# Start-up rescheduling of a fused adaLN attention and MoE kernel: row clears, the ones rows of the K operand, modulation rows and DRAM prefills

A Trainium2 kernel in raw Bass, reviewed for correctness before it was run.

## The reference

~~~python
import numpy as np
import jax
import jax.numpy as jnp
def _softmax(x, axis=-1):
    return jax.nn.softmax(x, axis=axis)
def _gelu(x):
    return jax.nn.gelu(x, approximate=True)
def _silu(x):
    return jax.nn.silu(x)
def _sigmoid(x):
    return jax.nn.sigmoid(x)
def _layernorm(x, axis=-1, eps=1e-05):
    m = jnp.mean(x, axis=axis, keepdims=True)
    v = jnp.var(x, axis=axis, keepdims=True)
    return (x - m) / jnp.sqrt(v + eps)
def _scatter_add(tgt, idx, src, axis=0):
    return tgt.at[idx].add(src)
def _segment_sum(src, seg, n):
    return jax.ops.segment_sum(src, seg, n)
kernel_name = 'mk_adaln_d1_jaxref_r8_9ca452'
def setup_inputs(seed: int=0):
    np.random.seed(seed)
    _w = jnp.asarray
    def _L0_attn_setup():
        import jax, jax.numpy as jnp
        import numpy as np
        B, T, C, H = (2, 256, 128, 16)
        D_K = C // H
        key = jax.random.key(seed)
        kx, kq, kk, kv, ko = jax.random.split(key, 5)
        std_qkv = (2.0 / (C + H * D_K)) ** 0.5
        std_o = (2.0 / (H * D_K + C)) ** 0.5
        return {'x': jax.random.normal(kx, (B, T, C), dtype=jnp.float32), 'Q': jax.random.normal(kq, (C, H, D_K), dtype=jnp.float32) * std_qkv, 'K': jax.random.normal(kk, (C, H, D_K), dtype=jnp.float32) * std_qkv, 'V': jax.random.normal(kv, (C, H, D_K), dtype=jnp.float32) * std_qkv, 'O': jax.random.normal(ko, (H * D_K, C), dtype=jnp.float32) * std_o}
    _L0_attn_in = _L0_attn_setup()
    def _L0_ffn_setup():
        import jax, jax.numpy as jnp
        import numpy as np
        E = 8
        K = 2
        CAP_FACTOR = 1.0
        key = jax.random.key(seed)
        ks = jax.random.split(key, 5)
        B, T, C, H = (4, 256, 128, 512)
        x = jax.random.normal(ks[0], (B, T, C), dtype=jnp.float32)
        Wr = jax.random.normal(ks[1], (C, E), dtype=jnp.float32) * 0.02
        br = jnp.zeros((E,), jnp.float32)
        W1 = jax.random.normal(ks[2], (E, C, H), dtype=jnp.float32) * 0.02
        b1 = jnp.zeros((E, H), jnp.float32)
        W2 = jax.random.normal(ks[3], (E, H, C), dtype=jnp.float32) * 0.02
        b2 = jnp.zeros((E, C), jnp.float32)
        return {'x': x, 'Wr': Wr, 'br': br, 'W1': W1, 'b1': b1, 'W2': W2, 'b2': b2}
    _L0_ffn_in = _L0_ffn_setup()
    _L0_c = _w((lambda *s: np.random.randn(*s).astype(np.float32) * 0.05)(8, 128))
    _L0_wmod = _w((lambda *s: np.random.randn(*s).astype(np.float32) * 0.05)(128, 6 * 128) * 128 ** (-0.5))
    _d = {'L0_attn_x': _L0_attn_in['x'], 'L0_attn_Q': _L0_attn_in['Q'], 'L0_attn_K': _L0_attn_in['K'], 'L0_attn_V': _L0_attn_in['V'], 'L0_attn_O': _L0_attn_in['O'], 'L0_ffn_Wr': _L0_ffn_in['Wr'], 'L0_ffn_br': _L0_ffn_in['br'], 'L0_ffn_W1': _L0_ffn_in['W1'], 'L0_ffn_b1': _L0_ffn_in['b1'], 'L0_ffn_W2': _L0_ffn_in['W2'], 'L0_ffn_b2': _L0_ffn_in['b2'], 'L0_c': _L0_c, 'L0_wmod': _L0_wmod}
    _x0 = _d['L0_attn_x']
    _d['L0_attn_x'] = jax.random.normal(jax.random.fold_in(jax.random.key(seed), 1), (8, 512, 128), dtype=_x0.dtype)
    del _x0
    return _d
def reference(L0_attn_x, L0_attn_Q, L0_attn_K, L0_attn_V, L0_attn_O, L0_ffn_Wr, L0_ffn_br, L0_ffn_W1, L0_ffn_b1, L0_ffn_W2, L0_ffn_b2, L0_c, L0_wmod):
    def _L0_attn_ref(x, Q, K, V, O):
        import jax, jax.numpy as jnp
        import numpy as np
        B, T, C, H = (2, 256, 128, 16)
        D_K = C // H
        d_k = Q.shape[-1]
        q = jnp.einsum('btc,chd->bhtd', x, Q)
        k = jnp.einsum('btc,chd->bhtd', x, K)
        v = jnp.einsum('btc,chd->bhtd', x, V)
        w = jnp.einsum('bhtd,bhzd->bhtz', q, k) * d_k ** 0.5
        t = w.shape[-1]
        mask = jnp.tril(jnp.ones((t, t), dtype=bool))
        w = jnp.where(mask, w, -jnp.inf)
        w = jax.nn.softmax(w, axis=-1)
        o = jnp.einsum('bhtz,bhzd->bhtd', w, v)
        b, h, tt, dk = o.shape
        o = jnp.transpose(o, (0, 2, 1, 3)).reshape(b, tt, h * dk)
        return jnp.einsum('bti,ic->btc', o, O)
    def _L0_ffn_ref(x, Wr, br, W1, b1, W2, b2):
        import jax, jax.numpy as jnp
        import numpy as np
        E = 8
        K = 2
        CAP_FACTOR = 1.0
        B, T, C = x.shape
        N = B * T
        xf = x.reshape(N, C)
        logits = xf @ Wr + br
        topv, topi = jax.lax.top_k(logits, K)
        gates = jax.nn.softmax(topv, axis=-1)
        rw = jnp.zeros((N, E), xf.dtype).at[jnp.arange(N)[:, None], topi].set(gates)
        cap = int(N * K / E * CAP_FACTOR)
        sel = jax.nn.one_hot(topi, E, dtype=jnp.int32).sum(1)
        rank = jnp.cumsum(sel, axis=0) - sel
        keep = (sel > 0) & (rank < cap)
        tok = jnp.broadcast_to(jnp.arange(N, dtype=jnp.int32)[:, None], (N, E))
        eid = jnp.broadcast_to(jnp.arange(E, dtype=jnp.int32)[None, :], (N, E))
        rank_c = jnp.where(keep, rank, cap)
        buf = jnp.full((E, cap), N, dtype=jnp.int32)
        buf = buf.at[eid, rank_c].set(tok, mode='drop')
        xpad = jnp.concatenate([xf, jnp.zeros((1, C), xf.dtype)], axis=0)
        xg = xpad[buf]
        h = jax.nn.gelu(jnp.einsum('ecd,edh->ech', xg, W1) + b1[:, None, :], approximate=False)
        out = jnp.einsum('ech,ehd->ecd', h, W2) + b2[:, None, :]
        rw_pad = jnp.concatenate([rw, jnp.zeros((1, E), rw.dtype)], axis=0)
        w = rw_pad[buf, jnp.arange(E, dtype=jnp.int32)[:, None]]
        weighted = out * w[..., None]
        final = jnp.zeros((N + 1, C), xf.dtype).at[buf.reshape(-1)].add(weighted.reshape(-1, C))
        return final[:N].reshape(B, T, C)
    x = L0_attn_x
    mod = (_silu(L0_c) @ L0_wmod).reshape(L0_c.shape[0], 6, 1, -1)
    sa, ca, ga, sb, cb, gb = (mod[:, 0], mod[:, 1], mod[:, 2], mod[:, 3], mod[:, 4], mod[:, 5])
    ga = (2 * (ga >= 0) - 1) * jnp.maximum(jnp.abs(ga), 0.25)
    gb = (2 * (gb >= 0) - 1) * jnp.maximum(jnp.abs(gb), 0.25)
    h = _layernorm(x, axis=-1) * (1 + ca) + sa
    x = x + ga * _L0_attn_ref(h, L0_attn_Q, L0_attn_K, L0_attn_V, L0_attn_O)
    h = _layernorm(x, axis=-1) * (1 + cb) + sb
    x = x + gb * _L0_ffn_ref(h, L0_ffn_Wr, L0_ffn_br, L0_ffn_W1, L0_ffn_b1, L0_ffn_W2, L0_ffn_b2)
    return x
_drawn_inputs = setup_inputs
def setup_inputs(seed=0):
    import zlib
    import numpy as np
    out = dict(_drawn_inputs(seed))
    spreads = {'L0_ffn_br': (0.0, 0.498), 'L0_ffn_b1': (0.0, 0.8), 'L0_ffn_b2': (0.0, 0.588)}
    factors = {'L0_ffn_Wr': 4.224, 'L0_ffn_W1': 7.452, 'L0_ffn_W2': 6.787}
    for name, (base, spread) in spreads.items():
        noise = np.random.default_rng([zlib.crc32(name.encode()), seed]).standard_normal(out[name].shape)
        drawn = base * np.exp(spread * noise) if base else spread * noise
        out[name] = jnp.asarray(drawn.astype(out[name].dtype))
    for name, factor in factors.items():
        out[name] = (out[name] * factor).astype(out[name].dtype)
    return out
~~~

## The kernel before

This version passed the check below.

Parts that the change does not touch are left out, as marked.

~~~python
from contextlib import ExitStack
import concourse.bass as bass
from concourse import mybir
F32 = mybir.dt.float32
BF16 = mybir.dt.bfloat16
U32 = mybir.dt.uint32
ALU = mybir.AluOpType
ACT = mybir.ActivationFunctionType
AX = mybir.AxisListType
P = 128
B, T, C, H = 8, 512, 128, 16
D = C // H
NT = T // P
N = B * T
E = 8
FF = 512
NF = FF // P
CAP = N * 2 // E
ROW = C + 2
FAR = 1.0e6
NEG = -3.0e38
EPS = 1e-5
SCALE = float(D) ** 0.5
HALVES = 2
HH = H // HALVES
ORDER = [0, 2, 4, 6, 1, 3, 5, 7]
PARTS = 3
QROWS = PARTS * D
SROWS = 96
MROW = 96
UNITS = ([(0, p, 1) for p in range(8)] + [(1, p, 1) for p in range(8)]
         + [(2, p, 2) for p in range(0, 8, 2)] + [(3, p, 4) for p in range(0, 8, 4)])
UH = len(UNITS)
UB = HALVES * UH
GROUPS = [range(0, 4), range(4, 8), range(8, 12), range(12, 16), range(16, 20), range(20, 22)]
GB = HALVES * len(GROUPS)
AT = {7: 0, 11: 1, 15: 2, 19: 3, 21: 4, 3: 5}
SRING = 3
PRING = UH // 2
# ... lines 40 to 49 left out
def adaln_moe_kernel(nc, x, wq, wk, wv, wo, wr, br, w1, b1, w2, b2, cT, wmod, out):
    ctx = ExitStack()
    with ctx:
        def sb(name, shape, dt=F32):
            return ctx.enter_context(nc.sbuf_tensor(name, shape, dt))
        def sem(name):
            return ctx.enter_context(nc.semaphore(name))
        qd = nc.dram_tensor("q_parts_dram", [QROWS, H, T], BF16).ap()
        kd = nc.dram_tensor("k_parts_dram", [5 * D, H, T], BF16).ap()
        modd = nc.dram_tensor("mod_dram", [B, 4 * C], F32).ap()
        slots = nc.dram_tensor("slots_dram", [E * CAP, ROW], F32).ap()
        picks = nc.dram_tensor("picks_dram", [2 * N, C], F32).ap()
# ... lines 62 to 150 left out
        ps = ctx.enter_context(nc.psum_tensor("ps", [P, 8, T], F32))
# ... lines 152 to 167 left out
        S = {n: sem(n) for n in names}
        two_in = [sem(f"two_in{b}") for b in range(B)]
        block = ctx.enter_context(nc.Block())
        def begun(b):
            return not isinstance(b, int) or 0 <= b < B
        def earlier(b, back=1):
            return not isinstance(b, int) or b >= back
        def timeline(eng, step):
            for t in range(-2, B + 2):
                step(t, t % 2)
        @block.sync
        def _(sp):
            sp.dma_start(xall[:, 0], x[0].rearrange("(j p) c -> p j c", p=P)).then_inc(S["x0_in"], 16)
            sp.dma_start(cT_sb[:, :], cT).then_inc(S["mod_w_in"], 16)
            sp.dma_start(wmod_sb, wmod).then_inc(S["mod_w_in"], 16)
            sp.dma_start(wq_sb[:, :], wq).then_inc(S["wqkv_in"], 16)
            sp.dma_start(wk_sb[:, :], wk).then_inc(S["wqkv_in"], 16)
            sp.dma_start(wv_sb[:, :], wv).then_inc(S["wqkv_in"], 16)
            sp.dma_start(xall[:, 1:B], x[1:B].rearrange("b (j p) c -> p b j c", p=P)).then_inc(S["x_in"], 16)
            sp.dma_start(wo_sb[:, :], wo).then_inc(S["wo_in"], 16)
            sp.dma_start(wr_sb[:, :], wr).then_inc(S["route_w_in"], 16)
            sp.dma_start(br_sb[:, :], br.partition_broadcast(P)).then_inc(S["route_w_in"], 16)
            sp.dma_start(b1_sb[:, :], b1).then_inc(S["b_in"], 16)
            sp.dma_start(b2_sb[:, :, :], b2.partition_broadcast(P)).then_inc(S["b_in"], 16)
            sp.wait_ge(S["mod_out"], 3)
            sp.dma_start(modd, mrow).then_inc(S["mod_stored"], 16)
            sp.wait_ge(S["mod_stored"], 16)
            sp.dma_start(modB[:, :, :], modd.partition_broadcast(P)).then_inc(S["modB_in"], 16)
            sp.wait_ge(S["consts"], 8)
            sp.dma_start(slots.rearrange("(p n) c -> p n c", p=P),
                         empty[:, None, :].to_broadcast([P, E * CAP // P, ROW])).then_inc(S["prefilled"], 16)
            sp.dma_start(picks.rearrange("(p n m) c -> p n (m c)", p=P, m=T // C),
                         zeros[:, None, :].to_broadcast([P, 2 * N // P // 4, T])).then_inc(S["prefilled"], 16)
            def load_rows(b, par, half):
                heads = slice(half * HH, (half + 1) * HH)
                done = S["half0_loaded" if half == 0 else "half1_loaded"]
                for j in range(PARTS):
                    r = slice(j * QROWS, (j + 1) * QROWS)
                    sp.dma_start(qrows[r, par, heads], qd[:, heads]).then_inc(done, 16)
                    sp.dma_start(krows[r, par, heads], kd[j * D:j * D + QROWS, heads]).then_inc(done, 16)
            def load_maxima(b, par, half):
                heads = slice(half * HH, (half + 1) * HH)
                sp.wait_ge(S["m_copied"], 2 * b + half + 1)
                for i in range(PARTS):
                    sp.dma_start(qrows[MROW + i:MROW + i + 1, par, heads],
                                 mT[i * HH:(i + 1) * HH, half]).then_inc(S[f"mrow{half}_in"], 16)
            def step(t, u):
                prep, att = t + 2, t
                if begun(att):
                    load_maxima(att, u, 1)
                if begun(prep):
                    if earlier(prep):
                        sp.wait_ge(S["half0_loaded"], 96 * prep)
                        sp.wait_ge(S["half1_loaded"], 96 * prep)
                    sp.wait_ge(S["q3"], prep + 1)
                    sp.dma_start(qd.rearrange("(a d) h t -> (d h) a t", a=PARTS), qpart[:, :, :])\
                      .then_inc(S["qk_stored"], 16)
                    sp.wait_ge(S["k3"], prep + 1)
                    sp.dma_start(kd[0:QROWS].rearrange("(a d) h t -> (d h) a t", a=PARTS), kpart[:, :, :])\
                      .then_inc(S["qk_stored"], 16)
                    sp.dma_start(kd[QROWS:5 * D].rearrange("(a d) h t -> (d h) a t", a=2), kpart[:, 0:2, :])\
                      .then_inc(S["qk_stored"], 16)
                    sp.wait_ge(S["qk_stored"], 48 * (prep + 1))
                    if not earlier(prep, 2):
                        sp.wait_ge(S[f"cleared{u}"], 1)
                    if begun(att):
                        sp.wait_ge(S["shifted"], UB * att + UH)
                    load_rows(prep, u, 0)
                if begun(t + 1):
                    load_maxima(t + 1, 1 - u, 0)
                if begun(prep):
                    if begun(att):
                        sp.wait_ge(S["shifted"], UB * att + UB)
                    load_rows(prep, u, 1)
            timeline(sp, step)
            def load_slots(n, q, e):
                if earlier(n, 2):
                    sp.wait_ge(S["slot_tr"], n - 1)
                    sp.wait_ge(S["dest_done"], n - 1)
                sp.dma_start(slotin[:, q % 2], slots[bass.ds(n * T, T), :].rearrange("(j p) c -> p j c", p=P))\
                  .then_inc(S[f"slot_in{q % 2}"], 16)
            def load_expert(e, par):
                if earlier(e, 2):
# ... lines 251 to 274 left out
        def _(pe):
# ... lines 276 to 282 left out
            mm(ps[0:B, M1, :], csilu[:, :], wmod_sb[:, 2 * C:6 * C], start=True, stop=True)\
                .then_inc(S["modrow_mm"], 1)
            pe.wait_ge(S["consts"], 8)
            pe.wait_ge(S["wqkv_in"], 48)
            pe.wait_ge(S["mod_T"], 2)
            pe.wait_ge(S["mod_row"], 1)
            def prepare(b, u, s):
                if s == 13:
# ... lines 291 to 310 left out
            def maxima_T(b, half):
                pe.wait_ge(S["n3"], 2 * b + half + 1)
                for j in range(NT):
                    last = nc.tensor.transpose(m1b[0:PARTS * HH, j * P:(j + 1) * P],
                                               mparts[:, half, j].rearrange("p a h -> p (a h)"), identb[:, :])
                last.then_inc(S["m_tr"], 1)
            def score(b, u, s):
# ... lines 318 to 320 left out
                if s % UH == 0:
                    pe.wait_ge(S[f"half{half}_loaded"], 96 * (b + 1))
                back, before = sbank_before(s)
                if not back or earlier(b):
                    pe.wait_ge(S["maxed"], UB * (b - back) + before + 1)
                bank = ps[:, SB_ + sbank(s), :]
                for i in range(nh):
                    h = half * HH + pos + i
                    mm(bank[:, i * w:(i + 1) * w], qrows[0:SROWS, u, h, qb * P:(qb + 1) * P],
                       krows[0:SROWS, u, h, 0:w], start=(i == 0), stop=False, skip_group_check=True)
                diag = bank[:, 0:nh * w].rearrange("p (n w) -> p n w", n=nh)[:, :, qb * P:w]
                mm(diag, identb[:, :], mask[:, 0:nh, :], start=False, stop=True,
                   skip_group_check=True).then_inc(S["scored"], 1)
            def shifted(b, u, s):
                half, (kind, pos, nh) = s // UH, UNITS[s % UH]
                w = width(kind)
                if s % UH == 0:
                    pe.wait_ge(S[f"mrow{half}_in"], 48 * (b + 1))
                if s >= 2 or earlier(b):
                    pe.wait_ge(S["expd"], UB * b + s - 1)
                bank = ps[:, TB + s % 2, :]
                for i in range(nh):
                    h = half * HH + pos + i
                    last = mm(bank[:, i * w:(i + 1) * w], krows[:, u, h, kind * P:(kind + 1) * P],
                              qrows[:, u, h, kind * P:T], start=True, stop=True)
                last.then_inc(S["shifted"], 1)
            def values(b, u, half, g):
                if g == 0:
                    if half == 0:
                        pe.wait_ge(S["v_placed"], b + 1)
                    if half or earlier(b):
                        pe.wait_ge(S["o_copied"], 2 * b + half)
                pe.wait_ge(S["masked"], UB * b + UH * half + GROUPS[g][-1] + 1)
                for v in GROUPS[g]:
                    kind, pos, nh = UNITS[v]
                    w = width(kind)
                    for i in range(nh):
                        grp, slt = (pos + i) % 4, (pos + i) // 4
                        head = half * HH + ORDER[pos + i]
                        last = mm(ps[32 * grp:32 * grp + 32, OB, kind * P:T], vpad[:, u, kind, head, :],
                                  prob[:, (half * UH + v) % PRING, i * w:(i + 1) * w],
                                  start=(kind == 0 and slt == 0), stop=(kind == 3 and slt == 1),
                                  skip_group_check=True)
                last.then_inc(S["pved"], 1)
# ... lines 365 to 502 left out
        def _(act):
# ... lines 504 to 506 left out
            act.wait_ge(S["modrow_mm"], 1)
            fn(mrow, ps[0:B, M1, :], ACT.Copy).then_inc(S["mod_row"], 1)
            act.wait_ge(S["mod_T"], 2)
            def prepare(b, u, s):
# ... lines 511 to 538 left out
            def copy_maxima(b, half):
                act.wait_ge(S["m_tr"], 2 * b + half + 1)
                if earlier(b):
                    act.wait_ge(S[f"mrow{half}_in"], 48 * b)
                fn(mT[:, half, :], m1b[0:PARTS * HH, 0:T], ACT.Copy).then_inc(S["m_copied"], 1)
            def exps(b, u, s):
                half, (kind, pos, nh) = s // UH, UNITS[s % UH]
# ... lines 546 to 592 left out
            def step(t, u):
                for s in range(UB):
# ... lines 595 to 598 left out
                    if begun(t - 2):
                        route(t - 2, u, s)
                    if s == 10 and begun(t):
                        copy_maxima(t, 1)
                    if s == 27 and begun(t):
                        copy_sums(t, 0)
                    if s == 32 and begun(t + 1):
                        copy_maxima(t + 1, 0)
                    if begun(t):
                        exps(t, u, s)
            timeline(act, step)
            def gelu(n, q, e):
                if not earlier(n):
                    act.wait_ge(S["b_in"], 32)
                if earlier(n, 2):
                    act.wait_ge(S["y_mm"], n - 1)
                for k in range(NF):
                    act.wait_ge(S["hid_mm"], NF * n + k + 1)
                    fn(hid[:, q % 2, k, :], ps[:, k, :], ACT.Gelu,
                       bias=b1_sb[:, bass.ds(NF * e + k, 1)]).then_inc(S["hid_done"], 1)
            for n in range(2 * E):
                gelu(n, n % 4, n // 2)
        @block.vector
        def _(dve):
            tt, ts, red = nc.vector.tensor_tensor, nc.vector.tensor_scalar, nc.vector.tensor_reduce
            stt, cp = nc.vector.scalar_tensor_tensor, nc.vector.tensor_copy
            dve.wait_ge(S["c_exp"], 1)
            ts(csig[:, :], csig[:, :], 1.0, None, ALU.add).then_inc(S["c_one"], 1)
            dve.wait_ge(S["c_one"], 1)
            nc.vector.reciprocal(csig[:, :], csig[:, :]).then_inc(S["c_rec"], 1)
            dve.wait_ge(S["c_rec"], 1)
            dve.wait_ge(S["mod_w_in"], 32)
            tt(csilu[:, :], csig[:, :], cT_sb[:, :], ALU.mult).then_inc(S["c_silu"], 1)
            dve.wait_ge(S["modT_mm"], 1)
            cp(saT[:, :], ps[:, M0, 0:B]).then_inc(S["mod_T"], 1)
            ts(caT[:, :], ps[:, M0, B:2 * B], 1.0, None, ALU.add).then_inc(S["mod_T"], 1)
            dve.wait_ge(S["mod_row"], 1)
            ts(msgn, mrow, 0.0, 2.0, ALU.is_ge, ALU.mult).then_inc(S["mod_sgn"], 1)
            dve.wait_ge(S["mod_sgn"], 1)
            ts(msgn, msgn, 1.0, None, ALU.subtract).then_inc(S["mod_sgn1"], 1)
            dve.wait_ge(S["mod_sgn1"], 1)
            for n, (a, z) in enumerate(((0, C), (3 * C, 4 * C))):
                tt(mrow[:, a:z], mrow[:, a:z], msgn[:, a:z], ALU.mult).then_inc(S["mod_abs"], 1)
                dve.wait_ge(S["mod_abs"], n + 1)
                ts(mrow[:, a:z], mrow[:, a:z], 0.25, None, ALU.max).then_inc(S["mod_max"], 1)
                dve.wait_ge(S["mod_max"], n + 1)
                tt(mrow[:, a:z], mrow[:, a:z], msgn[:, a:z], ALU.mult).then_inc(S["mod_out"], 1)
            ts(mrow[:, 2 * C:3 * C], mrow[:, 2 * C:3 * C], 1.0, None, ALU.add).then_inc(S["mod_out"], 1)
            nc.vector.memset(carry[:, :], 0.0).then_inc(S["carry0"], 1)
            dve.wait_ge(S["carry0"], 1)
            dve.wait_ge(S["consts_b"], 2)
            def prepare(b, u, s):
                if s == 0:
                    if isinstance(b, int) and b < 2:
                        dve.wait_ge(S["x_in" if b else "x0_in"], 16)
                    if earlier(b):
                        dve.wait_ge(S["s1_cen"], b)
                    red(l1s[:, 0, :], xall[:, b], AX.X, ALU.add).then_inc(S["s1_sum"], 1)
                if s == 2:
                    dve.wait_ge(S["s1_sum"], b + 1)
                    if earlier(b):
                        dve.wait_ge(S["s1_tr"], b)
                    stt(l1[:, :, :], l1s[:, 0, :].unsqueeze(2).to_broadcast([P, NT, C]), -1.0 / C, xall[:, b],
                        ALU.mult, ALU.add).then_inc(S["s1_cen"], 1)
                if s == 9:
                    dve.wait_ge(S["s1_rstd"], b + 1)
                    tt(l1[:, :, :], l1[:, :, :], l1s[:, 3, :].unsqueeze(2).to_broadcast([P, NT, C]), ALU.mult)\
                        .then_inc(S["s1_norm"], 1)
                for (z, z32, part, s1) in (("q", q32, qpart, 18), ("k", k32, kpart, 22)):
                    if s == s1:
                        dve.wait_ge(S[z + "1"], b + 1)
                        if earlier(b):
                            dve.wait_ge(S[z + "3"], b)
                        tt(z32[:, :], ps[:, M1, :], part[:, 0, :], ALU.subtract).then_inc(S[z + "r"], 1)
            def maximum(b, s):
                half, (kind, pos, nh) = s // UH, UNITS[s % UH]
                w = width(kind)
                dve.wait_ge(S["scored"], UB * b + s + 1)
                if s % UH == 0 and earlier(b):
                    dve.wait_ge(S["nr"], 2 * b + half - 1)
                red(negmax[:, half, NT - 1 - kind, pos:pos + nh],
                    ps[:, SB_ + sbank(s), 0:nh * w].rearrange("p (n w) -> p n w", n=nh),
                    AX.X, ALU.max, negate=True).then_inc(S["maxed"], 1)
            def split_maxima(b, half, n):
                z = 2 * b + half
# ... lines 684 to 690 left out
                if n == 1:
                    dve.wait_ge(S["n1"], z + 1)
                    tt(negrest[:, half], negmax[:, half], part(0), ALU.subtract).then_inc(S["nr"], 1)
                if n == 2:
                    dve.wait_ge(S["nr"], z + 1)
                    cp(part(1), negrest[:, half]).then_inc(S["n2"], 1)
                if n == 3:
                    dve.wait_ge(S["n2"], z + 1)
                    tt(part(2), negrest[:, half], part(1), ALU.subtract).then_inc(S["n3"], 1)
            def normalise(b, half, n):
                z = 2 * b + half
                sums = ps[:, M0, :].rearrange("p (x c) -> p x c", c=32)
                if n == 0:
                    dve.wait_ge(S["o_tr"], z + 1)
                    if earlier(b):
                        dve.wait_ge(S["o_norm"], 2 * z - 2)
                    nc.vector.reciprocal(rsum[:, half], sums[:, :, D:2 * D + 2:D + 1]).then_inc(S["o_rec"], 1)
                else:
                    dve.wait_ge(S["o_rec"], z + 1)
# ... lines 710 to 715 left out
                    tt(dst[:, :, :, D * i:D * i + D], src[:, :, :, (D + 1) * i:(D + 1) * i + D],
                       rs[:, :, :, i:i + 1].to_broadcast([P, NT, 4, D]), ALU.mult).then_inc(S["o_norm"], 1)
            def output(b, u, s):
                if s in (10, 11, 12):
# ... lines 720 to 724 left out
                if s == 24:
                    dve.wait_ge(S["x1_done"], b + 1)
                    if earlier(b):
                        dve.wait_ge(S["s2_cen"], b)
                    red(l2s[:, 0, :], xall[:, b], AX.X, ALU.add).then_inc(S["s2_sum"], 1)
                if s == 26:
                    dve.wait_ge(S["s2_sum"], b + 1)
                    if earlier(b):
                        dve.wait_ge(S["h2_a"], b)
                    stt(l2[:, :, :], l2s[:, 0, :].unsqueeze(2).to_broadcast([P, NT, C]), -1.0 / C, xall[:, b],
                        ALU.mult, ALU.add).then_inc(S["s2_cen"], 1)
                if s == 32:
                    dve.wait_ge(S["s2_rstd"], b + 1)
# ... lines 738 to 743 left out
            def route(b, u, s):
                if s == 7:
# ... lines 746 to 748 left out
                    tt(lg[:, :, :], ps[:, M0, 0:NT * E].rearrange("p (j e) -> p j e", j=NT),
                       over_tiles(br_sb[:, :]), ALU.add).then_inc(S["r_log"], 1)
                for k, (s0, src) in enumerate((((8, 8, 9, 9, 10), lg), ((11, 11, 12, 12, 13), lg2))):
                    z = str(k + 1)
                    prev = "r_log" if k == 0 else "r_log2"
                    if s == s0[0]:
                        dve.wait_ge(S[prev], b + 1)
                        if earlier(b):
                            dve.wait_ge(S["g_gap"], b)
                        red(top[:, k, :], src[:, :, :], AX.X, ALU.max).then_inc(S["r_top" + z], 1)
                    if s == s0[1]:
                        dve.wait_ge(S["r_top" + z], b + 1)
                        tt(eq[:, :, :], src[:, :, :], over_experts(top[:, k, :]), ALU.is_equal)\
                            .then_inc(S["r_eq" + z], 1)
                    if s == s0[2]:
                        dve.wait_ge(S["r_eq" + z], b + 1)
                        tt(pick[:, :, :], eq[:, :, :], over_tiles(erev[:, :]), ALU.mult).then_inc(S["r_pick" + z], 1)
                    if s == s0[3]:
                        dve.wait_ge(S["r_pick" + z], b + 1)
                        red(best[:, :], pick[:, :, :], AX.X, ALU.max).then_inc(S["r_best" + z], 1)
                    if s == s0[4]:
                        dve.wait_ge(S["r_best" + z], b + 1)
# ... lines 771 to 774 left out
                if s == 10:
                    dve.wait_ge(S["r_hot1"], b + 1)
                    stt(lg2[:, :, :], hot[:, 0], NEG, lg[:, :, :], ALU.mult, ALU.add).then_inc(S["r_log2"], 1)
                if s == 12:
                    dve.wait_ge(S["r_top2"], b + 1)
                    if earlier(b):
                        dve.wait_ge(S["g_exp"], b)
                    tt(gap[:, :], top[:, 1, :], top[:, 0, :], ALU.subtract).then_inc(S["g_gap"], 1)
                if s == 13:
                    dve.wait_ge(S["r_hot2"], b + 1)
                    if earlier(b):
                        dve.wait_ge(S["rank_mm"], b)
                    tt(sel[:, :, :], hot[:, 0], hot[:, 1], ALU.add).then_inc(S["r_sel"], 1)
                if s == 15:
                    dve.wait_ge(S["g_exp"], b + 1)
                    ts(gden[:, :], gexp[:, :], 1.0, None, ALU.add).then_inc(S["g_den"], 1)
                if s == 16:
                    dve.wait_ge(S["g_den"], b + 1)
                    if earlier(b):
                        dve.wait_ge(S["scattered"], 16 * 2 * NT * b)
                    nc.vector.reciprocal(rows[:, u, 0, :, C], gden[:, :]).then_inc(S["g_one"], 1)
                if s == 17:
                    dve.wait_ge(S["g_one"], b + 1)
                    tt(rows[:, u, 1, :, C], gexp[:, :], rows[:, u, 0, :, C], ALU.mult).then_inc(S["g_two"], 1)
                if s == 18:
                    dve.wait_ge(S["rank_mm"], b + 1)
# ... lines 801 to 803 left out
                    tt(rank[:, :, :], ps[:, M0, 0:NT * E].rearrange("p (j e) -> p j e", j=NT),
                       over_tiles(carry[:, :]), ALU.add).then_inc(S["r_rank"], 1)
                    dve.wait_ge(S["r_rank"], b + 1)
                    tt(carry[:, :], ps[:, M0, NT * E:(NT + 1) * E], carry[:, :], ALU.add)\
                        .then_inc(S["r_carry"], 1)
                if s == 19:
                    dve.wait_ge(S["r_rank"], b + 1)
                    if earlier(b):
                        dve.wait_ge(S["r_prod2"], b)
                    tt(slot[:, :, :], rank[:, :, :], over_tiles(eoff[:, :]), ALU.add).then_inc(S["r_slot"], 1)
                if s == 19:
                    if earlier(b):
# ... lines 816 to 821 left out
                if s == 20:
                    dve.wait_ge(S["r_slot"], b + 1)
                    for k in range(2):
                        last = tt(prod2[:, k], hot[:, k], slot[:, :, :], ALU.mult)
                    last.then_inc(S["r_prod2"], 1)
                if s == 21:
                    dve.wait_ge(S["r_prod"], b + 1)
                    if earlier(b):
                        dve.wait_ge(S["r_over"], b)
                    red(myrank[:, :, :], prod[:, :, :, :], AX.X, ALU.add).then_inc(S["r_myrank"], 1)
                if s == 22:
                    dve.wait_ge(S["r_prod2"], b + 1)
                    if earlier(b):
                        dve.wait_ge(S["r_index"], b)
                    red(myslot[:, :, :], prod2[:, :, :, :], AX.X, ALU.add).then_inc(S["r_myslot"], 1)
                if s == 23:
                    dve.wait_ge(S["r_myrank"], b + 1)
                    ts(over[:, :, :], myrank[:, :, :], float(CAP), FAR, ALU.is_ge, ALU.mult).then_inc(S["r_over"], 1)
                if s == 24:
                    dve.wait_ge(S["r_over"], b + 1)
                    dve.wait_ge(S["r_myslot"], b + 1)
                    if earlier(b):
                        dve.wait_ge(S["scattered"], 16 * 2 * NT * b)
                    tt(index[:, u], myslot[:, :, :], over[:, :, :], ALU.add).then_inc(S["r_index"], 1)
            def step(t, u):
                for s in range(UB):
                    if isinstance(t, int) and t == -2 and s in (10, 26):
                        z = s // 26
                        nc.vector.memset(qrows[64:P, z].bitcast(U32), 0).then_inc(S[f"clear{z}"], 1)
                    if isinstance(t, int) and t == -2 and s in (30, 43):
                        z = s // 43
                        dve.wait_ge(S[f"clear{z}"], 2)
                        nc.vector.memset(krows[MROW:MROW + PARTS, z, :, :], 1.0).then_inc(S[f"cleared{z}"], 1)
                    if s < 4 and begun(t):
                        split_maxima(t, 1, s)
                    if 23 <= s < 27 and begun(t + 1):
                        split_maxima(t + 1, 0, s - 23)
                    if begun(t + 2):
                        prepare(t + 2, u, s)
                    if begun(t - 2):
                        route(t - 2, u, s)
                    if begun(t - 1):
                        output(t - 1, 1 - u, s)
                    if s in (32, 33, 35) and begun(t):
                        normalise(t, 0, (32, 33, 35).index(s))
                    if begun(t + 1):
                        maximum(t + 1, s)
            timeline(dve, step)
            def slots_copy(n, q, e):
                dve.wait_ge(S["slot_tr"], n + 1)
                if earlier(n, 2):
# ... lines 873 to 879 left out
            def finish(n, q, e):
# ... lines 881 to 883 left out
                tt(ysum, ps[:, 4 + q % 2, :].rearrange("p (j c) -> p j c", j=NT),
                   b2_sb[:, bass.ds(e, 1), :].to_broadcast([P, NT, C]), ALU.add).then_inc(S["y_add"], 1)
                dve.wait_ge(S["y_add"], n + 1)
                dve.wait_ge(S["gate_done"], n + 1)
# ... lines 888 to 905 left out
            for b in range(B):
                dve.wait_ge(two_in[b], 32)
                tt(two[:, b, 0], two[:, b, 0], two[:, b, 1], ALU.add).then_inc(S["two_sum"], 1)
                dve.wait_ge(S["two_sum"], b + 1)
                tt(two[:, b, 0], two[:, b, 0], modB[:, b:b + 1, 3 * C:4 * C].to_broadcast([P, NT, C]),
                   ALU.mult).then_inc(S["two_gb"], 1)
        @block.gpsimd
        def _(pool):
# ... lines 914 to 918 left out
            ms(upper[:, :], 1.0).then_inc(S["ident0"], 1)
            ms(empty[:, :], 0.0).then_inc(S["ident0"], 1)
            ms(onesb[:, :], 1.0).then_inc(S["consts"], 1)
            ms(vhalf[:, :], -0.5).then_inc(S["consts"], 1)
            ms(zeros[:, :], 0.0).then_inc(S["consts"], 1)
            pool.wait_ge(S["ident0"], 5)
            ms(empty[:, C + 1:C + 2], FAR).then_inc(S["consts"], 1)
            sel_(out=ident[:, :], in_=ident[:, :], compare_op=ALU.not_equal, fill=1.0, base=0,
                 pattern=[[-1, P]], channel_multiplier=1).then_inc(S["consts"], 1)
            sel_(out=identb[:, :], in_=identb[:, :], compare_op=ALU.not_equal, fill=1.0, base=0,
                 pattern=[[-1, P]], channel_multiplier=1).then_inc(S["consts"], 1)
            sel_(out=mask[:, :, :], in_=mask[:, :, :], compare_op=ALU.is_ge, fill=NEG, base=0,
                 pattern=[[0, 4], [-1, P]], channel_multiplier=1).then_inc(S["consts"], 1)
            sel_(out=upper[:, :], in_=upper[:, :], compare_op=ALU.is_gt, fill=0.0, base=0,
                 pattern=[[1, P]], channel_multiplier=-1).then_inc(S["consts"], 1)
            nc.gpsimd.iota(erev[:, :], [[-1, E]], base=E, channel_multiplier=0,
                           allow_small_or_imprecise_dtypes=True).then_inc(S["consts_b"], 1)
            nc.gpsimd.iota(eoff[:, :], [[CAP, E]], base=0, channel_multiplier=0,
                           allow_small_or_imprecise_dtypes=True).then_inc(S["consts_b"], 1)
            nc.gpsimd.iota(tokid[:, :, :], [[N, 2], [P, NT]], base=0, channel_multiplier=1,
                           allow_small_or_imprecise_dtypes=True).then_inc(S["id_next"], 1)
            def clear(z):
                ms(krows[:, z].bitcast(U32), 0).then_inc(S[f"clear{z}"], 1)
            def clear_values():
                ms(vpad[:, :, :, :, :], 0.0).then_inc(S["vclear"], 1)
                pool.wait_ge(S["vclear"], 1)
# ... lines 945 to 947 left out
            def prepare(b, u, s):
                if s == 6:
                    pool.wait_ge(S["s1_var"], NT * (b + 1))
                    ts(l1s[:, 2, :], l1s[:, 1, :], 1.0 / C, EPS, ALU.mult, ALU.add).then_inc(S["s1_v"], 1)
                if s == 7:
                    pool.wait_ge(S["s1_v"], b + 1)
# ... lines 954 to 956 left out
                for (z, z32, part, s3) in (("q", q32, qpart, 21), ("k", k32, kpart, 25)):
                    if s == s3:
                        pool.wait_ge(S[z + "2"], b + 1)
                        if earlier(b):
                            pool.wait_ge(S["qk_stored"], 48 * b)
                        tt(part[:, 2, :], z32[:, :], part[:, 1, :], ALU.subtract).then_inc(S[z + "3"], 1)
            def place_values(b, par):
                if not earlier(b):
# ... lines 965 to 980 left out
            def output(b, u, s):
                if s == 2:
                    if earlier(b):
                        pool.wait_ge(S["proj_mm"], b)
                    else:
                        pool.wait_ge(S["wo_in"], 16)
                        pool.wait_ge(S["modB_in"], 16)
                    tt(wo_ga[:, :], wo_sb[:, :], modB[:, b, 0:C], ALU.mult).then_inc(S["wo_ga"], 1)
                if s == 30:
                    pool.wait_ge(S["s2_var"], NT * (b + 1))
                    ts(l2s[:, 2, :], l2s[:, 1, :], 1.0 / C, EPS, ALU.mult, ALU.add).then_inc(S["s2_v"], 1)
                if s == 31:
                    pool.wait_ge(S["s2_v"], b + 1)
# ... lines 994 to 996 left out
                if s == 33:
# ... lines 998 to 1000 left out
                    tt(h2[:, :, :], l2[:, :, :], modB[:, bass.ds(b, 1), 2 * C:3 * C].to_broadcast([P, NT, C]),
                       ALU.mult).then_inc(S["h2_a"], 1)
                if s == 35:
                    pool.wait_ge(S["h2_a"], b + 1)
# ... lines 1005 to 1008 left out
                    tt(rows[:, u, 0, :, 0:C], h2[:, :, :],
                       modB[:, bass.ds(b, 1), C:2 * C].to_broadcast([P, NT, C]), ALU.add).then_inc(S["h2_b"], 1)
            def route(b, u, s):
                if s == 12:
                    pool.wait_ge(S["id_next"], b + 1)
                    if earlier(b):
                        pool.wait_ge(S["scattered"], 16 * 2 * NT * b)
                    nc.gpsimd.tensor_copy(rows[:, u, :, :, C + 1], tokid[:, :, :]).then_inc(S["id_set"], 1)
                if s == 14:
                    pool.wait_ge(S["id_set"], b + 1)
                    ts(tokid[:, :, :], tokid[:, :, :], float(T), None, ALU.add).then_inc(S["id_next"], 1)
                if s == 26:
                    pool.wait_ge(S["r_index"], b + 1)
                    pool.wait_ge(S["g_two"], b + 1)
                    pool.wait_ge(S["rows_b"], b + 1)
                    pool.wait_ge(S["prefilled"], 32)
                if s >= 26 and s < 42 and s % 2 == 0:
                    k, j = divmod((s - 26) // 2, NT)
                    pool.indirect_dma_start(slots, bass.IndirectOffsetOnAxis(index[:, u, k, j:j + 1], 0),
                                            rows[:, u, k, j, :], None, bounds_check=E * CAP - 1,
                                            oob_is_err=False).then_inc(S["scattered"], 16)
            def step(t, u):
                for s in range(UB):
                    if isinstance(t, int) and t == -2:
                        if s == 8:
                            clear(0)
                        if s == 26:
                            clear_values()
                            clear(1)
                    if s == 5 and begun(t + 1):
                        place_values(t + 1, 1 - u)
                    if begun(t + 2):
                        prepare(t + 2, u, s)
                    if begun(t - 1):
                        output(t - 1, 1 - u, s)
                    if begun(t - 2):
                        route(t - 2, u, s)
                    if begun(t):
                        causal(t, s)
            timeline(pool, step)
            def send(n, q):
                pool.wait_ge(S["y_done"], n + 1)
                for j in range(NT):
                    pool.indirect_dma_start(picks, bass.IndirectOffsetOnAxis(dest[:, q, j:j + 1], 0),
                                            yout[:, q % 2, j, :], None, bounds_check=2 * N - 1,
                                            oob_is_err=False).then_inc(S[f"picked{q % 2}"], 16)
            for n in range(2 * E):
                send(n, n % 4)
            with pool.Fori(0, B) as b:
                pool.wait_ge(S["two_gb"], b + 1)
                tt(xall[:, b], xall[:, b], two[:, b, 0], ALU.add).then_inc(S["x2_done"], 1)
def kernel(L0_attn_x, L0_attn_Q, L0_attn_K, L0_attn_V, L0_attn_O, L0_ffn_Wr, L0_ffn_br, L0_ffn_W1,
           L0_ffn_b1, L0_ffn_W2, L0_ffn_b2, L0_c, L0_wmod):
    import numpy as np
    import concourse.bacc as bacc
    from concourse.bass_utils import run_bass_kernel_spmd
    heads = [half * HH + h for half in range(HALVES) for h in ORDER]
    def by_position(w):
# ... lines 1067 to 1084 left out
    aps = [nc.dram_tensor(n, a.shape, mybir.dt.from_np(a.dtype), kind="ExternalInput").ap()
           for n, a in arrays.items()]
    out = nc.dram_tensor("out_0", (B, T, C), F32, kind="ExternalOutput").ap()
# ... lines 1088 to 1091 left out
~~~

## The change

The change shortens the start of the kernel by taking work off the path to the first batch. The ones rows of `krows` are now filled by a DMA from `onesb` instead of a three-partition VectorE memset, and the tensor engine waits for them only where `shifted` reads them. The first clears of `qrows`, `krows` and `vpad` move to the idle time before the timelines. The modulation-row arithmetic moves into step 4 of the first VectorE trip, and the DRAM prefills of `slots` and `picks` move to trips 0 and 1 of the sync timeline.

~~~diff
--- before.py
+++ after.py
@@ -192,13 +192,20 @@
             sp.wait_ge(S["mod_out"], 3)
             sp.dma_start(modd, mrow).then_inc(S["mod_stored"], 16)
             sp.wait_ge(S["mod_stored"], 16)
             sp.dma_start(modB[:, :, :], modd.partition_broadcast(P)).then_inc(S["modB_in"], 16)
-            sp.wait_ge(S["consts"], 8)
-            sp.dma_start(slots.rearrange("(p n) c -> p n c", p=P),
-                         empty[:, None, :].to_broadcast([P, E * CAP // P, ROW])).then_inc(S["prefilled"], 16)
-            sp.dma_start(picks.rearrange("(p n m) c -> p n (m c)", p=P, m=T // C),
-                         zeros[:, None, :].to_broadcast([P, 2 * N // P // 4, T])).then_inc(S["prefilled"], 16)
+            for z in range(2):
+                sp.wait_ge(S[f"clear{z}"], 2)
+                sp.dma_start(krows[MROW:MROW + PARTS, z].rearrange("p h (n m) -> p (h n) m", m=P),
+                             onesb[0:PARTS, None, :].to_broadcast([PARTS, H * NT, P]))\
+                  .then_inc(S[f"cleared{z}"], 16)
+            def prefill(t):
+                if t == 0:
+                    sp.dma_start(slots.rearrange("(p n) c -> p n c", p=P),
+                                 empty[:, None, :].to_broadcast([P, E * CAP // P, ROW])).then_inc(S["prefilled"], 16)
+                if t == 1:
+                    sp.dma_start(picks.rearrange("(p n m) c -> p n (m c)", p=P, m=T // C),
+                                 zeros[:, None, :].to_broadcast([P, 2 * N // P // 4, T])).then_inc(S["prefilled"], 16)
             def load_rows(b, par, half):
                 heads = slice(half * HH, (half + 1) * HH)
                 done = S["half0_loaded" if half == 0 else "half1_loaded"]
                 for j in range(PARTS):
@@ -214,8 +221,9 @@
             def step(t, u):
                 prep, att = t + 2, t
                 if begun(att):
                     load_maxima(att, u, 1)
+                prefill(t)
                 if begun(prep):
                     if earlier(prep):
                         sp.wait_ge(S["half0_loaded"], 96 * prep)
                         sp.wait_ge(S["half1_loaded"], 96 * prep)
@@ -228,9 +236,9 @@
                     sp.dma_start(kd[QROWS:5 * D].rearrange("(a d) h t -> (d h) a t", a=2), kpart[:, 0:2, :])\
                       .then_inc(S["qk_stored"], 16)
                     sp.wait_ge(S["qk_stored"], 48 * (prep + 1))
                     if not earlier(prep, 2):
-                        sp.wait_ge(S[f"cleared{u}"], 1)
+                        sp.wait_ge(S[f"clear{u}"], 2)
                     if begun(att):
                         sp.wait_ge(S["shifted"], UB * att + UH)
                     load_rows(prep, u, 0)
                 if begun(t + 1):
@@ -335,8 +343,10 @@
                 half, (kind, pos, nh) = s // UH, UNITS[s % UH]
                 w = width(kind)
                 if s % UH == 0:
                     pe.wait_ge(S[f"mrow{half}_in"], 48 * (b + 1))
+                    if not earlier(b, 2):
+                        pe.wait_ge(S[f"cleared{b % 2}"], 16)
                 if s >= 2 or earlier(b):
                     pe.wait_ge(S["expd"], UB * b + s - 1)
                 bank = ps[:, TB + s % 2, :]
                 for i in range(nh):
@@ -621,8 +631,11 @@
         @block.vector
         def _(dve):
             tt, ts, red = nc.vector.tensor_tensor, nc.vector.tensor_scalar, nc.vector.tensor_reduce
             stt, cp = nc.vector.scalar_tensor_tensor, nc.vector.tensor_copy
+            def clear(z):
+                nc.vector.memset(qrows[64:P, z].bitcast(U32), 0).then_inc(S[f"clear{z}"], 1)
+            clear(0)
             dve.wait_ge(S["c_exp"], 1)
             ts(csig[:, :], csig[:, :], 1.0, None, ALU.add).then_inc(S["c_one"], 1)
             dve.wait_ge(S["c_one"], 1)
             nc.vector.reciprocal(csig[:, :], csig[:, :]).then_inc(S["c_rec"], 1)
@@ -631,23 +644,24 @@
             tt(csilu[:, :], csig[:, :], cT_sb[:, :], ALU.mult).then_inc(S["c_silu"], 1)
             dve.wait_ge(S["modT_mm"], 1)
             cp(saT[:, :], ps[:, M0, 0:B]).then_inc(S["mod_T"], 1)
             ts(caT[:, :], ps[:, M0, B:2 * B], 1.0, None, ALU.add).then_inc(S["mod_T"], 1)
-            dve.wait_ge(S["mod_row"], 1)
-            ts(msgn, mrow, 0.0, 2.0, ALU.is_ge, ALU.mult).then_inc(S["mod_sgn"], 1)
-            dve.wait_ge(S["mod_sgn"], 1)
-            ts(msgn, msgn, 1.0, None, ALU.subtract).then_inc(S["mod_sgn1"], 1)
-            dve.wait_ge(S["mod_sgn1"], 1)
-            for n, (a, z) in enumerate(((0, C), (3 * C, 4 * C))):
-                tt(mrow[:, a:z], mrow[:, a:z], msgn[:, a:z], ALU.mult).then_inc(S["mod_abs"], 1)
-                dve.wait_ge(S["mod_abs"], n + 1)
-                ts(mrow[:, a:z], mrow[:, a:z], 0.25, None, ALU.max).then_inc(S["mod_max"], 1)
-                dve.wait_ge(S["mod_max"], n + 1)
-                tt(mrow[:, a:z], mrow[:, a:z], msgn[:, a:z], ALU.mult).then_inc(S["mod_out"], 1)
-            ts(mrow[:, 2 * C:3 * C], mrow[:, 2 * C:3 * C], 1.0, None, ALU.add).then_inc(S["mod_out"], 1)
             nc.vector.memset(carry[:, :], 0.0).then_inc(S["carry0"], 1)
             dve.wait_ge(S["carry0"], 1)
             dve.wait_ge(S["consts_b"], 2)
+            def modulation_rows():
+                dve.wait_ge(S["mod_row"], 1)
+                ts(msgn, mrow, 0.0, 2.0, ALU.is_ge, ALU.mult).then_inc(S["mod_sgn"], 1)
+                dve.wait_ge(S["mod_sgn"], 1)
+                ts(msgn, msgn, 1.0, None, ALU.subtract).then_inc(S["mod_sgn1"], 1)
+                dve.wait_ge(S["mod_sgn1"], 1)
+                for n, (a, z) in enumerate(((0, C), (3 * C, 4 * C))):
+                    tt(mrow[:, a:z], mrow[:, a:z], msgn[:, a:z], ALU.mult).then_inc(S["mod_abs"], 1)
+                    dve.wait_ge(S["mod_abs"], n + 1)
+                    ts(mrow[:, a:z], mrow[:, a:z], 0.25, None, ALU.max).then_inc(S["mod_max"], 1)
+                    dve.wait_ge(S["mod_max"], n + 1)
+                    tt(mrow[:, a:z], mrow[:, a:z], msgn[:, a:z], ALU.mult).then_inc(S["mod_out"], 1)
+                ts(mrow[:, 2 * C:3 * C], mrow[:, 2 * C:3 * C], 1.0, None, ALU.add).then_inc(S["mod_out"], 1)
             def prepare(b, u, s):
                 if s == 0:
                     if isinstance(b, int) and b < 2:
                         dve.wait_ge(S["x_in" if b else "x0_in"], 16)
@@ -844,15 +858,12 @@
                         dve.wait_ge(S["scattered"], 16 * 2 * NT * b)
                     tt(index[:, u], myslot[:, :, :], over[:, :, :], ALU.add).then_inc(S["r_index"], 1)
             def step(t, u):
                 for s in range(UB):
-                    if isinstance(t, int) and t == -2 and s in (10, 26):
-                        z = s // 26
-                        nc.vector.memset(qrows[64:P, z].bitcast(U32), 0).then_inc(S[f"clear{z}"], 1)
-                    if isinstance(t, int) and t == -2 and s in (30, 43):
-                        z = s // 43
-                        dve.wait_ge(S[f"clear{z}"], 2)
-                        nc.vector.memset(krows[MROW:MROW + PARTS, z, :, :], 1.0).then_inc(S[f"cleared{z}"], 1)
+                    if t == -2 and s == 4:
+                        modulation_rows()
+                    if t == -2 and s == 26:
+                        clear(1)
                     if s < 4 and begun(t):
                         split_maxima(t, 1, s)
                     if 23 <= s < 27 and begun(t + 1):
                         split_maxima(t + 1, 0, s - 23)
@@ -1028,14 +1039,10 @@
                                             rows[:, u, k, j, :], None, bounds_check=E * CAP - 1,
                                             oob_is_err=False).then_inc(S["scattered"], 16)
             def step(t, u):
                 for s in range(UB):
-                    if isinstance(t, int) and t == -2:
-                        if s == 8:
-                            clear(0)
-                        if s == 26:
-                            clear_values()
-                            clear(1)
+                    if t == -2 and s == 26:
+                        clear(1)
                     if s == 5 and begun(t + 1):
                         place_values(t + 1, 1 - u)
                     if begun(t + 2):
                         prepare(t + 2, u, s)
@@ -1044,8 +1051,10 @@
                     if begun(t - 2):
                         route(t - 2, u, s)
                     if begun(t):
                         causal(t, s)
+            clear(0)
+            clear_values()
             timeline(pool, step)
             def send(n, q):
                 pool.wait_ge(S["y_done"], n + 1)
                 for j in range(NT):
~~~

## The check

The check is the build for the chip, then a run in the instruction-level simulator with its race detector on. The run must end, and the outputs must be finite and agree with the reference within bounds. The ways it can end:

A. it passes
B. a data race: two accesses to the same memory (SBUF, PSUM or DRAM) that nothing orders, a PSUM bank conflict among them
C. a semaphore race: a wait that different increments can meet, or an increment or clear that is not ordered with a wait and can change what the wait sees
D. deadlock or hang: instructions wait on each other for ever, whether the build finds the cycle, the simulator stops, or the run times out
E. NaN or inf turns up in an output or on the way
F. wrong values: finite, but they differ from the reference by more than the check allows
G. a read of memory that was never written or still holds another tile's data, or an access out of bounds
H. the build refuses the kernel: no space, an operand or instruction that the hardware rules do not allow, or a check of the builder such as low-precision accumulation
I. the chip stops the program with an error

## The review, before the run

**Ones rows, `krows[96:99, z]`.**
- Pool zeroes all 128 partitions in `clear(z)`, then SP writes ones. SP first executes `sp.wait_ge(S[f"clear{z}"], 2)`. That semaphore gets exactly one increment from VectorE and one from Pool, so 2 means both are done.
- The only reader of rows 96 and up is `shifted`, since `score` stops at `SROWS = 96`. For b = 0 and 1 it waits `cleared{b % 2}` ≥ 16, met by one DMA worth 16. Here `u` equals `b % 2`, so the parity matches. Later batches inherit the order, and nothing rewrites those rows in the timeline.
- `load_rows` writes partitions 0 to 71, disjoint from 96 to 98. Waiting `clear{u}` instead of `cleared{u}` is therefore enough for it.
- Shapes: the destination [3, 16, 512] becomes [3, 64, 128], and the source broadcasts to `[PARTS, H * NT, P]` = [3, 64, 128]. This needs `onesb` to be bf16 and 128 wide. Its name and its apparent role as the all-ones partner of `upper` suggest both. Other dtypes would need a cast, which this queue cannot do.

**`onesb` before its DMA.** The direct `consts` wait is gone. The memset of `onesb` precedes `clear(0)` in Pool order, and SP waits for that later instruction's increment. Each core finishes its share in order, so completion of the later memset covers the earlier one. Existing code relies on later increments covering earlier instructions on PE and VectorE (`last.then_inc`).

**Deadlock.** SP now stays before its timeline until both `clear(1)` calls, at t = -2, s = 26.
- VectorE reaches that point through `x0_in`, `mod_row`, `q1` and `k1`. Pool reaches it through `s1_var`, `q2` and `k2`.
- In the code shown, these come from PE, ACT, VectorE and Pool working on batch 0, from DMAs that SP issued earlier. None needs SP's timeline.
- `mod_out` = 3 is reached at VectorE s = 4, after `mod_row`, which PE and ACT provide before their loops. No cycle.

**Prefills.** Two DMAs are issued at t = 0 and t = 1, giving 32. Pool waits 32 at route(0), which is t = 2, s = 26. SP at t = 1 needs only `m_copied` = 4, from ACT's trip 1. `empty` and `zeros` are ordered by PE's `consts` 8 wait, through the projection chain to `q3`, which SP waited for at t = -2. `picks` is first scattered after Pool's timeline.

**Clears moved early.** `qrows[64:P, 0]` is cleared before any load, and SP's wait orders both. `clear_values()` waits only on its own `vclear` in the lines shown. Rows 72 to 95 and 99 to 127 stay zero, so no unwritten bytes enter a matmul.

**Modulation rows.** The sequence and its own-engine waits are unchanged. `mod_out` still reaches 3 before `modd` is stored. PE still waits `mod_row` before M1 is reused, so no PSUM bank conflict appears. Arithmetic is identical.

**Least trust.** `mrow`, `msgn` and `wmod_sb` are used without an index, so they look like views of other buffers in lines not shown.
- If `wmod_sb` lay in `krows`, `qrows` or `vpad`, the earlier clears would race with its DMA.
- If `msgn` shared `l1`, step 4 would overwrite the centred rows written at s = 2.
- `mrow` cannot plausibly share a batch-0 preparation buffer: the old version already left SP's read of it unordered with those writes.
- A buffer first used in the expert phase is the natural host for all three. That leaves a residual risk, not a demonstrated fault.

The smaller doubts are the dtype and width of `onesb`, and whether the race detector accepts Pool order for it.

Chances: A 78%, B 9%, C 1%, D 2%, E 1%, F 4%, G 1%, H 3%, I 1%.
Forecast: A.

## The result

The version passed the check.

## Which parts matter

Each of these was run through the same check:

- the change without its part at lines 635 to 646 (from `dve.wait_ge(S["mod_row"], 1)`) of the kernel before: failed with a data race ("RaceCondition: Single-core race (core 0) / READ(prob) without proper synchronization with prior op WRITE(prob) which is DVE instruction #19, but this READ is only synchronized with DVE instructions through #17. / Prior Instruction I-5965 : DVE TensorScalarPtr wait:S[mod_row]>=1 out=[dt.float32@prob_set+1536:[[5632, 8], [1, 512]]] in=[dt.float32@prob_set+1024:[[5632, 8], [1, 512]], 0, 2] op0=AluOpType.is_ge reverse0=False op1=AluOpType.mult reverse1=False apply_transpose=False is_tensor_scalar_addr=False is_scalar_tensor_tensor=False is_tensor_tensor_scan")
- the change without its part at lines 650 to 854 (from `def prepare(b, u, s):`) of the kernel before: deadlocked ("DeadlockException: Deadlock detected! / simulate(): machine quiescent with 43 timeline(s) still parked — deadlock: /   core 0 I-4336: parked on SemWait { wait: SyncWait { sync_type: semaphore, id: 134, ant_name: Some("s1_cen"), wait_mode: sem_ge_imm, wait_value: Some(2), wait_reg: None }, receive_overhead_ns: 4 }")

## Why

**Modulation rows: two runs decide this.** Nine VectorE instructions move from before the timeline into trip t = -2, `s == 4`. The removal of the old copy and the new call must go together.

With the old copy left in, the block runs twice. Counting VectorE instructions in that version:
- `clear(0)` is 1, and `csig` to `caT` are 2 to 6.
- The old block is 7 to 15, and `memset(carry)` is 16.
- The `s == 0` sum is 17, the `s == 2` centring is 18, and the second `is_ge` is 19.

The tool names write #19, an `is_ge` waiting on `mod_row`, and says the read is ordered only through #17. That fits the second subtract. Its `mod_sgn` ≥ 1 was already met by the first pass, and #17 is the sum the centring had waited for. In the passing version each counter starts at zero, so every wait refers to the intended increment.

With the new `modulation_rows` and the new step lines left out, the block runs nowhere. The old step's `qrows` clears and `krows` ones memsets stay in that version; their waits are met, so they do not cause the stop.
- SP stops, in code order, at `sp.wait_ge(S["mod_out"], 3)`, before its timeline. `load_rows(0, ...)` never runs, and PE's `half0_loaded` wait is never met.
- VectorE reaches trip t = -1, `s = 0`, and stops in `maximum(0, 0)` on `scored` ≥ 1. Batch 1's centring comes at `s == 2`, so `s1_cen` stays at 1.
- The printed waiter wants `s1_cen` ≥ 2. Its engine is not printed, and it is a victim. The holder is SP's missing `mod_out`.

**Storage of `mrow` and `msgn`.** The race text places them in `prob_set` at +1024 and +1536, with 512 fp32 on 8 partitions. This is attention storage. SP waits `mod_stored` ≥ 16 before it issues any `load_maxima`. PE's first `shifted` waits `mrow{half}_in`, and the exponentials consume `shifted` (their wait is in lines not printed). So SP's read ends before probabilities are written.

**Clears.** SP now waits `clear0` and `clear1` ≥ 2 before its timeline. Each has one VectorE and one Pool increment, at `s == 26` of t = -2 or earlier. Those trips need no SP timeline work. Placing VectorE's `clear(1)` after `maximum(0, 0)` would close a cycle, because SP would hold the loads that `scored` needs (not run). The order matters for `qrows`: partitions 64 to 71 are both cleared and loaded.

**Ones rows.** The writer is now a DMA, and `shifted` waits `cleared{b % 2}` ≥ 16 for b = 0 and 1. `score` reads only 96 rows. Both outer sizes are 3, so by the Trainium skill's "DMA: Bandwidth & Descriptors" three engines carry the copy and the semaphore jumps to 13 at once. Keeping the old threshold of 1 would not wait for the data (not run).

**Sources without `consts`.** The fills of `onesb`, `zeros` and `empty` precede Pool's `clear(0)` in its queue, and SP waits for that increment. The phrase "only synchronized with DVE instructions through #17" shows the detector counting order as a prefix of an engine's queue.

**Prefills.** Two DMAs of 16, at t = 0 and t = 1, meet Pool's `prefilled` ≥ 32 at t = 2, `s == 26`. SP at t = 1 needs `m_copied` ≥ 4, which ACT gives at `s == 10` of its trip 1.

**Not settled.** No run isolates the ones DMA, the early clears or the prefills. The host of `wmod_sb` is not shown.

## On a chip

The pass does not show that the start became faster, since no timing is printed. On a chip, the ones DMA relies on a later Pool increment covering the earlier `onesb` fill of partitions 0 to 2, which belong to one core; the Trainium skill's "GPSIMD Engine Reference" supports this, because each core works through its share in order and an instruction completes only when every core is done. No chip run is shown.

## The review in hindsight

The forecast was right. What decided it was counting `clear{z}` as one VectorE and one Pool increment, checking that neither engine needs SP's timeline to reach `s == 26`, and placing `prefilled` = 32 ahead of Pool's t = 2 wait.

Naming `mrow` and `msgn` as probable views was also right. The guess about their host was wrong: "A buffer first used in the expert phase is the natural host for all three." The race text puts both in `prob_set`. The declarations are in lines left out, so the guess could not be checked. The closing order was visible, though: SP's `mod_stored` wait comes before every `load_maxima`, and PE's `mrow{half}_in` wait comes before `shifted`. Tracing where SP's read of `mrow` ends would have cleared attention buffers as hosts of `mrow`; the doubts about `wmod_sb` and about `msgn` in `l1` would have stayed.

The review could also have ordered `empty` and `zeros` more shortly. SP's wait for Pool's `clear0` already covers them, without the path through PE to `q3`.

## What to carry to other kernels

When a block guarded by its own counters is moved, check that it runs exactly once. A second pass can find its waits already met and race, and a missing pass leaves the waiter parked, as the two runs show. When a fill changes from an engine memset to a DMA, raise the wait to the DMA's full increment (16 here, where nothing else increments that semaphore), since any smaller count can be reached before all the data has landed. In a deadlock report, walk back from the printed wait to the first producer that never ran.
